# A change to a kernel

A Trainium2 kernel in raw Bass. Each change is traced through the code before it is run; then its result is given, and at the end why.

## The inputs

From the reference program:

~~~python
kernel_name = 'mk_xattn_ffn_d1_seqx_r2_5c1a54'
~~~

The reference program's inputs, by name, type and shape:

~~~text
x: float32 [2, 1024, 2048]
ctx_4096: float32 [2, 2048, 2048]
L0_xattn_x1_scale: float32 [1]
L0_xattn_x1_zp: float32 [1]
L0_xattn_x2_scale: float32 [1]
L0_xattn_x2_zp: float32 [1]
L0_ffn_w_gate: float32 [1024, 2048]
L0_ffn_s_wgate: float32 [1024]
L0_ffn_w_up: float32 [1024, 2048]
L0_ffn_s_wup: float32 [1024]
L0_ffn_w_down: float32 [2048, 1024]
L0_ffn_s_wdown: float32 [2048]
L0_ffn_inv_gate: float32 [2048]
L0_ffn_inv_up: float32 [2048]
L0_ffn_inv_inter: float32 [1024]
~~~

## The kernel

This version passes the check below. Parts that the changes do not touch are left out, as marked.

~~~python
import concourse.bass as bass
from concourse import mybir
from contextlib import ExitStack
EPS = 1e-5
QUANT_FLOOR = 1e-8
INV_QMAX = 1.0 / 127.0
LIMIT = 10.0
CENTRE = 128.0
EXPONENT = 0x7F800000
def build(nc, x, ctx_in, s1_in, z1_in, s2_in, z2_in, w_gate, sw_gate, w_up, sw_up, w_down, sw_down,
          inv_gate, inv_up, inv_inter, out):
    fp32, fp16, bf16 = mybir.dt.float32, mybir.dt.float16, mybir.dt.bfloat16
    u8, i8, u32 = mybir.dt.uint8, mybir.dt.int8, mybir.dt.uint32
    ALU, ACT, AX = mybir.AluOpType, mybir.ActivationFunctionType, mybir.AxisListType
    ds = bass.ds
    B, M, D = x.shape
    I = w_gate.shape[0]
    P = 128
    NT = B * M // P
    TB = NT // B
    KT = D // P
    KI = I // P
    CW = 512
    NCH = D // CW
    BLK = 4
    G1 = NT * NCH
    XR = 6
    CS = 5
    QUADS = B * NCH * 4
    LASTROW = NT // BLK * NCH - 1
# ... lines 31 to 33 left out
    x2_d = nc.dram_tensor("x2_scratch", (NT * P, D), fp32).ap()
    qi_d = nc.dram_tensor("qi_scratch", (NT * P, I), fp16).ap()
    whi_d = nc.dram_tensor("w_hi_scratch", (I, D), fp16).ap()
    wlo_d = nc.dram_tensor("w_lo_scratch", (I, D), fp16).ap()
    rs_d = nc.dram_tensor("row_scales", (2 * I + D,), fp32).ap()
    with ExitStack() as stack:
        base = (nc.sbuf_base + 63) // 64 * 64
        KB = 1024
        def at(name, kb, shape, dt):
            return nc.alloc_sbuf_tensor_at(name, shape, dt, offset=base + int(kb * KB))
        def sem(name):
            return stack.enter_context(nc.semaphore(name))
        slots_c = at("ctx_slots", 0, [P, 8, KT, CW], fp16)
        slots_w = at("gate_up_slots", 0, [P, 8, KT, 2, CW // 2], fp16)
        slots_d = at("down_slots", 0, [P, 8, KI, 2, CW], fp16)
        X = at("x_tiles", 80, [P, XR, D], fp32)
        Z = 128
        cst = at("ctx_stage", Z, [P, 2, 4, CW], fp32)
        cst_more = [at("ctx_stage2", 64, [P, 4, CW], fp32), at("ctx_stage3", 72, [P, 4, CW], fp32)]
        wst = [at("w_stage0", Z + 16, [P, D], fp32), at("w_stage1", Z, [P, D], fp32)]
        whi = [at("w_hi0", Z + 24, [P, D], fp16), at("w_hi1", Z + 8, [P, D], fp16)]
        wlo = [at("w_lo0", Z + 12, [P, D], fp16), at("w_lo1", Z + 74, [P, D], fp16)]
        wjunk = [at("w_abs_junk0", Z + 24, [P, D], bf16), at("w_abs_junk1", Z + 8, [P, D], bf16)]
        q1T = at("q1T", Z + 28, [P, XR, KT, P], fp16)
        colb = at("col_bias", Z + 52, [P, CS, CW], fp32)
        xq = [at("x_q16_even", Z + 62, [P, D], fp16), at("x_q16_odd", Z + 74, [P, D], fp16)]
        xi8 = at("x_i8", Z + 66, [P, D], i8)
        acc = at("ctx_colacc", Z + 68, [P, 4, CW], fp16)
        cu8 = at("ctx_u8", Z + 72, [P, 4, CW], u8)
        swgu_b = at("gate_up_scales_b", Z, [P, 4, CW], fp32)
        gu = at("gate_and_up", Z + 8, [P, 2, CW], fp32)
        invi_b = at("inv_inter_b", Z + 12, [P, I], fp32)
        inter = at("inter_bf16", Z + 24, [P, I], bf16)
        qi8 = at("qi_i8", Z + 24, [P, I], i8)
        qi16 = at("qi_f16", Z + 26, [P, I], fp16)
        QT = [at("qT_even", Z + 28, [P, 2, KT, P], fp16), at("qT_odd", Z + 16, [P, 2, KT, P], fp16)]
# ... lines 70 to 75 left out
        q16 = at("q_f16", Z + 74, [P, D], fp16)
        tmp = at("down_tmp", Z, [P, 4, CW], fp32)
        qiT = at("qiT", Z + 36, [P, XR, KI, P], fp16)
        swd_b = at("down_scale_b", Z + 52, [P, NCH, CW], fp32)
        dst = [at("d_stage0", Z + 62, [P, I], fp32), at("d_stage1", Z + 70, [P, I], fp32)]
        dhi = [at("d_hi0", Z + 66, [P, I], fp16), at("d_hi1", Z + 74, [P, I], fp16)]
# ... lines 82 to 87 left out
        def small(n):
            used[0] += n
            assert used[0] <= 384
            return smalls[:, used[0] - n:used[0]]
# ... lines 92 to 101 left out
        z1c = small(1)
        cbs, rta, rtb = small(1), small(1), small(1)
        sw = small(2 * KI + KT)
        swa = small(2 * KI + KT)
        wsum, wsc, wisc = small(2), small(2), small(1)
        amax, rq = small(1), small(1)
        sgu = small(4)
        si, si_now = small(NT), small(1)
        ps = stack.enter_context(nc.psum_tensor("ps", [P, 8, CW], fp32))
        params_in, sw_in, setup = sem("params_in"), sem("sw_in"), sem("setup")
        scalars_ready, const_ready = sem("scalars_ready"), sem("const_ready")
        x_loaded = [sem(f"x_loaded{i}") for i in range(XR)]
        mv_ready, ln_ready, x_quantised, xq_ready = sem("mv_ready"), sem("ln_ready"), sem("x_quantised"), sem("xq_ready")
        q1t_ready = [sem(f"q1t_ready{i}") for i in range(BLK)]
        x2_stored = [sem(f"x2_stored{i}") for i in range(BLK)]
        c_loaded = [sem(f"c_loaded{i}") for i in range(4)]
        c_quant, c_cast = sem("c_quant"), sem("c_cast")
        acc_step, acc_ready, colsum_done, colbias_ready = sem("acc_step"), sem("acc_ready"), sem("colsum_done"), sem("colbias_ready")
        pe_done, evac_done, xadj_done = sem("pe_done"), sem("evac_done"), sem("xadj_done")
        pool_chain, stats_ready = sem("pool_chain"), sem("stats_ready")
        w_loaded = [sem("w_loaded0"), sem("w_loaded1")]
        hi_moved = [sem("hi_moved0"), sem("hi_moved1")]
        lo_moved = [sem("lo_moved0"), sem("lo_moved1")]
        hi_kept, lo_kept = sem("hi_kept"), sem("lo_kept")
        kept_hi_moved = [sem("kept_hi_moved0"), sem("kept_hi_moved1")]
        kept_lo_moved = [sem("kept_lo_moved0"), sem("kept_lo_moved1")]
        swa_ready = sem("swa_ready")
        wsum_ready, wsc_step, wsc_ready = sem("wsum_ready"), sem("wsc_step"), sem("wsc_ready")
        hi_ready, lo_ready = sem("hi_ready"), sem("lo_ready")
        rs_stored = sem("rs_stored")
        invg_in, invu_in, invi_in = sem("invg_in"), sem("invu_in"), sem("invi_in")
# ... lines 133 to 144 left out
        out_stored = [sem(f"out_stored{s}") for s in range(XR)]
        groups = [(g % BLK, g // BLK) for g in range(16)]
        groups += [(BLK + g // 8 * 2 + g % 2, g % 8 // 2) for g in range(16)]
        groups += [(2 * BLK + g % BLK, g // BLK) for g in range(16)]
        groups += [(3 * BLK + g // 4 * 2 + g % 2, g % 4 // 2) for g in range(8)]
        groups += [(3 * BLK + g % BLK, 2 + g // BLK) for g in range(8)]
        chunk_of = [c + NCH * (m // TB) for m, c in groups]
        last_group = {m: max(g for g in range(G1) if groups[g][0] == m) for m in range(NT)}
        chunk_end = [max(g for g in range(G1) if chunk_of[g] == j) + 1 for j in range(B * NCH)]
        quad_at = {}
        for j, at_groups in ((1, (0, 1, 2, 3)), (2, (4, 5, 6, 7)), (3, (8, 9, 10, 11)), (4, (14, 15, 16, 17)),
                             (5, (26, 28, 29, 30)), (6, (31, 32, 33, 34)), (7, (35, 36, 37, 38))):
            for i, g in enumerate(at_groups):
                quad_at[g] = 4 * j + i
        last_add_at = {0: 0, 4: 1, 8: 2, 12: 3, 18: 4, 31: 5, 35: 6, 39: 7}
        stage_of = [q % 4 if q < 16 else q % 2 for q in range(QUADS)]
        before = [max([p for p in range(q) if stage_of[p] == stage_of[q]], default=None) for q in range(QUADS)]
        stages = [cst[:, 0, :, :], cst[:, 1, :, :]] + [stage[:, :, :] for stage in cst_more]
        def quad_in(q):
            return 16 * sum(stage_of[p] == stage_of[q] for p in range(q + 1))
        colsum_at = {0: 0, 4: 1, 8: 2, 12: 3, 21: 4, 32: 5, 36: 6, 40: 7}
        ln_at = {12: 4, 13: 5, 18: 6, 19: 7, 21: 8, 22: 9, 25: 10, 27: 11, 39: 12, 40: 13, 48: 14, 49: 15}
        PAIR = [(4, 7), (0, 3), (1, 2), (5, 6)]
        jobs = [(k, t) for k in (2, 3) for t in range(4)]
        KEPT = len(jobs)
        jobs += [(1, 2), (1, 3), (0, 2), (0, 3), (0, 0), (0, 1), (1, 0), (1, 1)]
        jobs += [(k, t) for k in range(4, 8) for t in range(4)]
        jobs_until = [max(n for n, job in enumerate(jobs) if job[0] == k) + 1 for k in range(8)]
        NJ = 2 * KI
        def w_rows(n):
            part, t = jobs[n]
            if part >= 4:
                return w_down[((part - 4) * 4 + t) * P:((part - 4) * 4 + t + 1) * P, :]
            return (w_gate, w_up)[part % 2][(part // 2 * 4 + t) * P:(part // 2 * 4 + t + 1) * P, :]
        free_at = {3: chunk_end[3], 7: last_group[11] + 1, 4: chunk_end[4], 0: chunk_end[5], 1: chunk_end[6],
                   2: chunk_end[7], 5: G1, 6: G1}
        kept_at = {4 + 4 * n: n for n in range(KEPT)}
        job_at = {41: 8, 42: 9, 50: 10, 51: 11, 53: 12, 55: 13, 57: 14, 59: 15}
        LO_OF = [1] * KEPT + [n % 2 for n in range(KEPT, NJ - 1)] + [0]
        def moves(n):
            return 16 * ((n - KEPT) // 2 + 1)
        D_SLOT, D_FREE = [4, 0, 3, 1], [1, 2, 2, 3]
        FIRST = XR * NCH
        groups3 = [(g % XR, g // XR) for g in range(FIRST)]
        def halves(ap):
            return ap.rearrange("p (a b) -> p a b", a=2)
        def pair(k):
            a, b = PAIR[k]
            return slots_w[:, a:b + 1:b - a, :, :, :]
        def wait_apart(eng, semaphore, value):
            if not isinstance(value, int):
                value = eng.snap(eng.to_reg(value))
                eng.wait_ge(const_ready, 1)
            eng.wait_ge(semaphore, value)
        block = stack.enter_context(nc.Block())
        @block.sync
        def _(sp):
            def load_x(m):
                if m >= XR:
                    sp.wait_ge(x2_stored[(m - XR) % BLK], 16 * ((m - XR) // BLK + 1))
                sp.dma_start(X[:, m % XR, :], x_f[m * P:(m + 1) * P, :]).then_inc(x_loaded[m % XR], 16)
            def transpose_x(m):
                sp.wait_ge(xq_ready, m + 1)
                if m >= XR:
                    sp.wait_ge(pe_done, last_group[m - XR] + 1)
                sp.dma_start_transpose(q1T[:, m % XR, :, :], xq[m % 2 if m < BLK else 0][:, :]).then_inc(q1t_ready[m % BLK], 16)
            def store_x2(m):
                sp.wait_ge(evac_done, last_group[m] + 1)
                sp.dma_start(x2_d[m * P:(m + 1) * P, :], X[:, m % XR, :]).then_inc(x2_stored[m % BLK], 16)
# ... lines 214 to 222 left out
            def move_w(n, parts=(0, 1)):
                k, t = jobs[n]
                if n < NJ:
                    slot = PAIR[k][t // 2]
                    sp.wait_ge(pe_done, free_at[slot])
                    if slot >= 5:
                        for m in ((10, 11) if slot == 7 else range(NT - BLK, NT)):
                            sp.wait_ge(x2_stored[m % BLK], 16 * (m // BLK + 1))
                    cols = slice(t % 2 * P, (t % 2 + 1) * P)
                    to = [slots_w[:, slot, :, hl, cols] for hl in range(2)]
                    hi, lo = whi[n % 2], wlo[LO_OF[n]]
                else:
                    slot = D_SLOT[k - 4]
                    sp.wait_ge(pe_done, 2 * G1 - 4 + D_FREE[k - 4])
                    to = [slots_d[:, slot, :, hl, t * P:(t + 1) * P] for hl in range(2)]
                    hi, lo = dhi[n % 2], dlo[n % 2]
                if 0 in parts:
                    sp.wait_ge(hi_ready, n + 1)
                    sp.dma_start_transpose(to[0], hi[:, :]).then_inc(hi_moved[n % 2], 16)
                if 1 in parts:
                    sp.wait_ge(lo_ready, n + 1)
                    sp.dma_start_transpose(to[1], lo[:, :]).then_inc(lo_moved[n % 2], 16)
            def keep_w(n, part):
                ready, kept, buf, to = ((hi_ready, hi_kept, whi[0], whi_d), (lo_ready, lo_kept, wlo[1], wlo_d))[part]
                sp.wait_ge(ready, n + 1)
                sp.dma_start(to[n * P:(n + 1) * P, :], buf[:, :]).then_inc(kept, 16)
            def move_kept(n):
                k, t = jobs[n]
                slot = PAIR[k][t // 2]
                sp.wait_ge(pe_done, free_at[slot])
                if slot >= 5:
                    for m in range(NT - BLK, NT):
                        sp.wait_ge(x2_stored[m % BLK], 16 * (m // BLK + 1))
                sp.wait_ge(hi_kept, 16 * KEPT)
                sp.wait_ge(lo_kept, 16 * KEPT)
                cols = slice(t % 2 * P, (t % 2 + 1) * P)
                for hl, (moved, src) in enumerate(((kept_hi_moved, whi_d), (kept_lo_moved, wlo_d))):
                    if n >= 2:
                        sp.wait_ge(moved[n % 2], 16 * (n // 2))
                    sp.dma_start_transpose(slots_w[:, slot, :, hl, cols], src[n * P:(n + 1) * P, :])\
                      .then_inc(moved[n % 2], 16)
            def load_x2_first():
                sp.wait_ge(q1t_ready[(NT - 1) % BLK], 16 * (NT // BLK))
                sp.wait_ge(colsum_done, B * NCH)
                sp.wait_ge(c_cast, QUADS)
                sp.wait_ge(x2_stored[0], 16)
                sp.dma_start(bufA[:, :], x2_d[0:P, :]).then_inc(x2_loaded, 16)
                sp.wait_ge(pe_done, last_group[11] + 1)
                sp.dma_start(invg_b[:, :], inv_gate.partition_broadcast(P)).then_inc(invg_in, 16)
            def load_invu_first():
                sp.wait_ge(xadj_done, G1)
                sp.dma_start(bufB[:, :], inv_up.partition_broadcast(P)).then_inc(invu_first, 16)
            def transpose_q(which, t, s):
                wait_apart(sp, q16_ready[which], t + 1)
                if isinstance(t, int) and t == 0:
                    sp.wait_ge(pe_done, G1 - 3 + which)
                else:
                    wait_apart(sp, pe_done, t * 4 + (G1 - 8 + 3 + which))
                sp.dma_start_transpose(QT[s][:, which, :, :], q16[:, :]).then_inc(qT_ready[which][s], 16)
            def load_x2(t):
                wait_apart(sp, q8_ready[0], t)
                sp.dma_start(bufA[:, :], x2_d[ds(t * P, P), :]).then_inc(x2_loaded, 16)
            def store_qi(t):
                wait_apart(sp, qi16_ready, t + 1)
                sp.dma_start(qi_d[ds(t * P, P), :], qi16[:, :]).then_inc(qi_stored, 16)
            events = []
            for m in range(NT):
                events.append((last_group[m] + 1.3, store_x2, (m,)))
                if m + XR < NT:
                    events.append((last_group[m] + 2.8, load_x, (m + XR,)))
            for g, m in ln_at.items():
                events.append((g + 2.3, transpose_x, (m,)))
            for g, n in job_at.items():
                slot = PAIR[jobs[n][0]][jobs[n][1] // 2]
                events.append((max(g + 1.7, free_at[slot] + (1.5 if slot == 7 else 0) + n * 0.01), move_w, (n, (0,))))
                events.append((max(g + 2.5, free_at[slot] + (1.5 if slot == 7 else 0) + n * 0.01), move_w, (n, (1,))))
            for g, n in kept_at.items():
                events.append((g + 5.35, keep_w, (n, 0)))
                events.append((g + 5.4, keep_w, (n, 1)))
            for n in range(2):
                events.append((62.5 + 0.1 * n, move_kept, (n,)))
            events.append((51.8, load_x2_first, ()))
            events.append((52.4, load_invu_first, ()))
            events.append((60.2, load_x2, (1,)))
            events.append((61.1, transpose_q, (0, 0, 0)))
            events.append((63.0, transpose_q, (1, 0, 0)))
            for _, what, which in sorted(events, key=lambda e: e[0]):
                what(*which)
            sp.wait_ge(pe_done, G1)
            sp.dma_start(invu_b[:, :], inv_up.partition_broadcast(P)).then_inc(invu_in, 16)
            for b in range(2):
                sp.wait_ge(lo_moved[b], moves(NJ - 2 + b))
            sp.dma_start(invi_b[:, :], inv_inter.partition_broadcast(P)).then_inc(invi_in, 16)
            for n in range(2, 4):
                move_kept(n)
            transpose_q(0, 1, 1)
            load_x2(2)
            for n in range(4, KEPT):
                move_kept(n)
            transpose_q(1, 1, 1)
            def position2(t, s):
                store_qi(t - 1)
                transpose_q(0, t + 1, 1 - s)
                if not isinstance(t, int) or t + 2 < NT:
                    load_x2(t + 2)
                transpose_q(1, t + 1, 1 - s)
# ... lines 329 to 336 left out
            def slot3(t):
                return t if t < XR else (t - XR) % 5
            def fetch_qi(t):
                q = slot3(t)
                sp.dma_start_transpose(qiT[:, q, :, :], qi_d[t * P:(t + 1) * P, :]).then_inc(qiT_ready[q], 16)
            def fetch_x2(t):
                q = slot3(t)
                sp.dma_start(X[:, q, :], x2_d[t * P:(t + 1) * P, :]).then_inc(x2r_loaded[q], 16)
            def store_out(t):
                q = slot3(t)
                sp.wait_ge(res_ready, FIRST - XR + t + 1 if t < XR else t * NCH + NCH)
                sp.dma_start(out_f[t * P:(t + 1) * P, :], X[:, q, :]).then_inc(out_stored[q], 16)
            sp.wait_ge(xs_ready[1], NT)
# ... lines 350 to 352 left out
            for n in range(NJ + 4, NJ + 7):
                move_w(n)
            sp.wait_ge(pe_done, 2 * G1)
            for t in range(3):
                fetch_x2(t)
# ... lines 358 to 366 left out
            for t in range(NT):
                store_out(t)
                new = t + XR if t < 5 else t + 5
                if t != 5 and new < NT:
                    sp.wait_ge(out_stored[slot3(t)], 16 * (1 if t < XR else 2))
                    fetch_qi(new)
                    fetch_x2(new)
            for q in range(XR):
                sp.wait_ge(out_stored[q], 16 * sum(slot3(t) == q for t in range(NT)))
        @block.scalar
        def _(act):
            act.preload_act_table(ACT.Silu)
            def load_quad(q):
                j, kq = q // 4, q % 4
                if before[q] is not None:
                    act.wait_ge(c_quant, before[q] + 1)
                act.dma_start(stages[stage_of[q]],
                              ctx_f[j // NCH, :, 4 * kq:4 * kq + 4, (j % NCH) * CW:(j % NCH + 1) * CW])\
                   .then_inc(c_loaded[stage_of[q]], 16)
            def cast_quad(q):
                j, kq = q // 4, q % 4
                act.wait_ge(c_quant, q + 1)
                for new in range(QUADS):
                    if before[new] == q:
                        load_quad(new)
                if j >= CS:
                    act.wait_ge(pe_done, chunk_end[j - CS])
                nc.scalar.activation(slots_c[:, j % CS, 4 * kq:4 * kq + 4, :], cu8[:, :, :], ACT.Copy,
                                     bias=-CENTRE).then_inc(c_cast, 1)
            act.dma_start(qp[:, 2:3], s2_in.partition_broadcast(P)).then_inc(params_in, 16)
            act.dma_start(qp[:, 3:4], z2_in.partition_broadcast(P)).then_inc(params_in, 16)
            for q in range(4):
                load_quad(q)
            def quantise_x(m):
                act.wait_ge(ln_ready, m + 1)
                act.wait_ge(x_loaded[m % XR], 16 * (m // XR + 1))
                if m >= 1:
                    act.wait_ge(xq_ready, m)
                nc.scalar.activation(xi8[:, :], X[:, m % XR, :], ACT.Identity, bias=b1[:, m:m + 1],
                                     scale=a1[:, m:m + 1]).then_inc(x_quantised, 1)
                act.wait_ge(x_quantised, m + 1)
                if m >= 2:
                    old = m - 2 if m <= BLK else m - 1
                    act.wait_ge(q1t_ready[old % BLK], 16 * (old // BLK + 1))
                nc.scalar.activation(xq[m % 2 if m < BLK else 0][:, :], xi8[:, :], ACT.Copy,
                                     accum_out=rowsum[:, m:m + 1]).then_inc(xq_ready, 1)
            def col_bias(j, g):
                act.wait_ge(colsum_done, j + 1)
                if j >= CS:
                    act.wait_ge(xadj_done, chunk_end[j - CS])
                nc.scalar.activation(colb[:, j % CS, :], ps[:, (g + 3) % 8, :], ACT.Identity, bias=0.0,
                                     scale=cbs[:, 0:1]).then_inc(colbias_ready, 1)
            def load_w(n):
                if n == NJ or n == NJ + 1:
                    act.wait_ge(xs_ready[1], NT)
                    act.wait_ge(q8_ready[0], NT)
                    act.wait_ge(qT_ready[1][1], 16 * (NT // 2))
                elif n <= KEPT:
                    if n:
                        act.wait_ge(lo_ready, n)
                elif n == KEPT + 1:
                    act.wait_ge(c_quant, QUADS)
                else:
                    act.wait_ge(lo_ready, n - 1)
                stage = wst[0] if n < KEPT else (wst if n < NJ else dst)[n % 2]
                act.dma_start(stage[:, :], w_rows(n)).then_inc(w_loaded[n % 2], 16)
            def split_abs(n):
                b = n % 2
                s = 0 if n < KEPT else b
                stage, junk = (wst[s], wjunk[s]) if n < NJ else (dst[b], djunk[b])
                act.wait_ge(w_loaded[b], 16 * (n // 2 + 1))
                if 1 <= n <= KEPT:
                    act.wait_ge(hi_kept, 16 * n)
                elif n >= KEPT + 2 and n not in (NJ, NJ + 1):
                    act.wait_ge(hi_moved[b], moves(n - 2))
                nc.scalar.activation(junk[:, :], stage[:, :], ACT.Abs, accum_out=wsum[:, b:b + 1]).then_inc(wsum_ready, 1)
            def split_hi(n):
                b = n % 2
                s = 0 if n < KEPT else b
                stage, hi = (wst[s], whi[s]) if n < NJ else (dst[b], dhi[b])
                act.wait_ge(wsc_ready, n + 1)
                nc.scalar.activation(hi[:, :], stage[:, :], ACT.Identity, bias=0.0,
                                     scale=wsc[:, b:b + 1]).then_inc(hi_ready, 1)
            def split_next(n):
                split_hi(n)
                if n + 1 < len(jobs) and n + 1 != NJ:
                    split_abs(n + 1)
                if n + 2 < len(jobs) and n + 2 not in (NJ, NJ + 1):
                    load_w(n + 2)
            def h_bf16(t, s):
                act.wait_ge(ln_ready, t + (NT + 1))
                if not isinstance(t, int) or t >= 1:
                    act.wait_ge(xs_ready[1], t)
                act.wait_ge(x2_loaded, t * 16 + 16)
                nc.scalar.activation(hb[:, :], bufA[:, :], ACT.Identity, bias=b2[:, s:s + 1],
                                     scale=a2[:, s:s + 1]).then_inc(hb_ready, 1)
            def cast_q(which, t, count, s):
                act.wait_ge(q8_ready[which], t + 1)
                if which == 1:
                    act.wait_ge(qT_ready[0][s], count)
                elif not isinstance(t, int) or t >= 1:
                    act.wait_ge(qT_ready[1][1 - s], count)
                nc.scalar.activation(q16[:, :], q8[:, :], ACT.Copy).then_inc(q16_ready[which], 1)
            act.wait_ge(scalars_ready, 1)
            quantise_x(0)
            cast_quad(0)
            cast_quad(1)
            quantise_x(1)
            cast_quad(2)
            cast_quad(3)
            quantise_x(2)
            quantise_x(3)
            for g in range(G1):
                if g in quad_at:
                    cast_quad(quad_at[g])
                if g in colsum_at:
                    col_bias(colsum_at[g], g)
                if g in ln_at:
                    quantise_x(ln_at[g])
                if g - 3 in kept_at:
                    split_hi(kept_at[g - 3])
                if g - 2 in kept_at:
                    split_abs(kept_at[g - 2])
                if g in kept_at:
                    load_w(kept_at[g])
                if g == 39:
                    load_w(KEPT)
                    load_w(KEPT + 1)
                if g == 40:
                    split_abs(KEPT)
                if g in job_at:
                    split_next(job_at[g])
                if g == 54:
                    h_bf16(0, 0)
                if g == 58:
                    act.wait_ge(lo_moved[1], moves(NJ - 3))
                    cast_q(0, 0, 16, 0)
                if g == 61:
                    cast_q(1, 0, 16, 0)
            h_bf16(1, 1)
            cast_q(0, 1, 16, 1)
            def silu(t, half):
                act.wait_ge(evac_done, t * 4 + (G1 + 2 * half + 1))
                nc.scalar.activation(gu[:, 0, :], gu[:, 0, :], ACT.Silu).then_inc(silu_ready, 1)
            def cast_qi(t):
                act.wait_ge(qi8_ready, t + 1)
                if not isinstance(t, int) or t >= 1:
                    act.wait_ge(qi_stored, t * 16)
                nc.scalar.activation(qi16[:, :], qi8[:, :], ACT.Copy).then_inc(qi16_ready, 1)
            def position(t, s, ahead, count):
                silu(t, 0)
                if ahead:
                    h_bf16(t + 1, 1 - s)
                    cast_q(0, t + 1, count, 1 - s)
                silu(t, 1)
                if ahead:
                    cast_q(1, t + 1, count + (16 if s == 1 else 0), 1 - s)
                cast_qi(t)
            silu(0, 0)
# ... lines 526 to 546 left out
        def _(pool):
            steps = [0]
            def link(ins):
                steps[0] += 1
                ins.then_inc(pool_chain, 1)
                pool.wait_ge(pool_chain, steps[0])
            nc.gpsimd.memset(ones[:, :], 1.0).then_inc(const_ready, 1)
            link(nc.gpsimd.memset(nhalf[:, :], -0.5))
            def load_scales():
                for k in range(4):
                    part = (sw_gate, sw_up)[k % 2][k // 2 * CW:(k // 2 + 1) * CW]
                    pool.dma_start(sw[:, 4 * k:4 * k + 4], part.rearrange("(t p) -> p t", p=P),
                                   allow_slow_non_contiguous=True).then_inc(sw_in, 16)
                pool.dma_start(sw[:, 2 * KI:], sw_down.rearrange("(t p) -> p t", p=P),
                               allow_slow_non_contiguous=True).then_inc(sw_in, 16)
            STORED = [2, 3, 0, 1, 4, 5, 6, 7]
            def store_scales(k):
                pool.wait_ge(swa_ready, jobs_until[k])
                if STORED.index(k):
                    pool.wait_ge(rs_stored, 16 * STORED.index(k))
                pool.dma_start(rs_d[k * CW:(k + 1) * CW].rearrange("(t p) -> p t", p=P), swa[:, 4 * k:4 * k + 4],
                               allow_slow_non_contiguous=True).then_inc(rs_stored, 16)
            def spread_scales(k):
                pool.wait_ge(rs_stored, 16 * (STORED.index(k) + 1))
                if k < 4:
                    pool.wait_ge(lo_ready, NJ)
                    to = swgu_b[:, k, :]
                else:
                    pool.wait_ge(q8_ready[1], NT)
                    to = swd_b[:, k - 4, :]
                pool.dma_start(to, rs_d[k * CW:(k + 1) * CW].partition_broadcast(P)).then_inc(sw_b_in[k], 16)
            def ln1_scalars(m):
                pool.wait_ge(mv_ready, m + 1)
                link(nc.gpsimd.tensor_scalar(ptmp[:, :], mv1[:, 2 * m + 1:2 * m + 2], EPS, None, ALU.add))
                link(nc.gpsimd.tensor_tensor(ptmp[:, :], ptmp[:, :], nhalf[:, :], ALU.pow))
                if m >= 1:
                    pool.wait_ge(ln_ready, m)
                link(nc.gpsimd.tensor_scalar(a1[:, m:m + 1], ptmp[:, :], is1[:, 0:1], None, ALU.mult))
                link(nc.gpsimd.tensor_scalar(pneg[:, :], a1[:, m:m + 1], -1.0, None, ALU.mult))
                nc.gpsimd.tensor_scalar(b1[:, m:m + 1], mv1[:, 2 * m:2 * m + 1], pneg[:, 0:1], z1c[:, 0:1],
                                        ALU.mult, ALU.add).then_inc(ln_ready, 1)
            def adjust(g):
                (m, c), j = groups[g], chunk_of[g]
                if c == 0:
                    pool.wait_ge(xq_ready, m + 1)
                    link(nc.gpsimd.tensor_scalar(rterm[:, m:m + 1], rowsum[:, m:m + 1], rta[:, 0:1], rtb[:, 0:1],
                                                 ALU.mult, ALU.add))
                    link(nc.gpsimd.tensor_scalar(X[:, m % XR, :], X[:, m % XR, :], 1.0, rterm[:, m:m + 1],
                                                 ALU.mult, ALU.add))
                pool.wait_ge(colbias_ready, j + 1)
                part = X[:, m % XR, c * CW:(c + 1) * CW]
                nc.gpsimd.tensor_tensor(part, part, colb[:, j % CS, :], ALU.add).then_inc(xadj_done, 1)
            pool.wait_ge(scalars_ready, 1)
            for m in range(BLK):
# ... lines 601 to 638 left out
            def gate_up_scales():
                for k in STORED[:4]:
                    store_scales(k)
                for k in range(4):
                    spread_scales(k)
                pool.wait_ge(invu_in, 16)
            smooth(1, 1, gate_up_scales)
            with pool.Fori(1, NT // 2) as p:
                for s in range(2):
                    smooth(p * 2 + s, s)
            def residual(g, q, c, buf, count):
                pool.wait_ge(evac_done, g + (2 * G1 + 1))
                pool.wait_ge(x2r_loaded[q], count)
                part = X[:, q, c * CW:(c + 1) * CW]
                nc.gpsimd.tensor_tensor(part, part, tmp[:, buf, :], ALU.add).then_inc(res_ready, 1)
            for k in (4, 5):
                store_scales(k)
# ... lines 656 to 667 left out
        def _(dve):
            n_setup = [0]
            def link(ins):
                n_setup[0] += 1
                ins.then_inc(setup, 1)
                dve.wait_ge(setup, n_setup[0])
# ... lines 674 to 684 left out
            def quant_quad(q):
                dve.wait_ge(c_loaded[stage_of[q]], quad_in(q))
                if q >= 1:
                    dve.wait_ge(c_cast, q)
                nc.vector.tensor_scalar(cu8[:, :, :], stages[stage_of[q]], is2[:, 0:1], qp[:, 3:4],
                                        ALU.mult, ALU.add).then_inc(c_quant, 1)
            def col_add(q):
# ... lines 692 to 700 left out
                else:
                    dve.wait_ge(acc_step, 2 * j + kq - 1)
                    ins = nc.vector.tensor_tensor(acc[:, :, :], acc[:, :, :], part, ALU.add)
                ins.then_inc(acc_ready if kq == 3 else acc_step, 1)
            def row_stats(src, mv, n):
                if not isinstance(n, int) or n >= 1:
                    dve.wait_ge(mv_ready, n)
                for c in range(NCH):
                    ins = nc.vector.bn_stats(stats[:, 6 * c:6 * c + 6], src[:, c * CW:(c + 1) * CW])
                ins.then_inc(stats_ready, 1)
                wait_apart(dve, stats_ready, n + 1)
                nc.vector.bn_aggr(mv, stats[:, :]).then_inc(mv_ready, 1)
            def ln1_stats(m):
                dve.wait_ge(x_loaded[m % XR], 16 * (m // XR + 1))
                row_stats(X[:, m % XR, :], mv1[:, 2 * m:2 * m + 2], m)
            def evacuate(g):
                m, c = groups[g]
                dve.wait_ge(pe_done, g + 1)
                dve.wait_ge(xadj_done, g + 1)
                part = X[:, m % XR, c * CW:(c + 1) * CW]
                nc.vector.scalar_tensor_tensor(part, ps[:, g % 8, :], s12[:, 0:1], part,
                                               ALU.mult, ALU.add).then_inc(evac_done, 1)
            def split_scale(n):
                b, col = n % 2, 4 * jobs[n][0] + jobs[n][1]
                power = wsc[:, b:b + 1]
                dve.wait_ge(wsum_ready, n + 1)
                if n >= 2:
                    dve.wait_ge(lo_ready, n - 1)
                nc.vector.tensor_scalar(power, wsum[:, b:b + 1], 1e-30, None, ALU.max).then_inc(wsc_step, 1)
                dve.wait_ge(wsc_step, 3 * n + 1)
                nc.vector.tensor_scalar(power.bitcast(u32), power.bitcast(u32), EXPONENT, EXPONENT,
                                        ALU.bitwise_and, ALU.bitwise_xor).then_inc(wsc_step, 1)
                dve.wait_ge(wsc_step, 3 * n + 2)
                nc.vector.tensor_scalar(power, power, 8192.0, None, ALU.mult).then_inc(wsc_ready, 1)
                dve.wait_ge(wsc_ready, n + 1)
                if n >= 1:
                    dve.wait_ge(swa_ready, n)
                nc.vector.reciprocal(wisc[:, :], power).then_inc(wsc_step, 1)
                dve.wait_ge(wsc_step, 3 * n + 3)
                nc.vector.tensor_tensor(swa[:, col:col + 1], sw[:, col:col + 1], wisc[:, :], ALU.mult)\
                  .then_inc(swa_ready, 1)
            def split_lo(n):
                b = n % 2
                s = 0 if n < KEPT else b
                stage, hi, lo = (wst[s], whi[s], wlo[LO_OF[n]]) if n < NJ else (dst[b], dhi[b], dlo[b])
                dve.wait_ge(hi_ready, n + 1)
                if n == 0:
                    dve.wait_ge(q1t_ready[BLK - 1], 16)
                elif n < NJ:
                    for m in [m for m in range(n) if LO_OF[m] == LO_OF[n]][-1:]:
                        if m < KEPT:
                            dve.wait_ge(lo_kept, 16 * KEPT if n >= KEPT else 16 * n)
                        else:
                            dve.wait_ge(lo_moved[m % 2], moves(m))
                elif n >= NJ + 2:
                    dve.wait_ge(lo_moved[b], moves(n - 2))
                nc.vector.scalar_tensor_tensor(lo[:, :], stage[:, :], wsc[:, b:b + 1], hi[:, :],
                                               ALU.mult, ALU.subtract).then_inc(lo_ready, 1)
            def split_next(n):
                split_lo(n)
                if n + 1 < len(jobs) and n + 1 != NJ:
                    split_scale(n + 1)
            def quantise(which, t, s, first):
                buf = (bufA, bufB)[which]
                scale = sgu[:, 2 * s + which:2 * s + which + 1]
                dve.wait_ge(xs_ready[which], t + 1)
                nc.vector.tensor_reduce(amax[:, :], buf[:, :], AX.X, ALU.max, apply_absolute_value=True)\
                  .then_inc(q_step, 1)
                dve.wait_ge(q_step, first + 1)
                if not isinstance(t, int) or t >= 2:
                    dve.wait_ge(evac_done, t * 4 + (G1 - 4))
                nc.vector.tensor_scalar(scale, amax[:, :], INV_QMAX, QUANT_FLOOR, ALU.mult, ALU.max).then_inc(q_step, 1)
                dve.wait_ge(q_step, first + 2)
                if which == 1:
                    dve.wait_ge(q8_ready[0], t + 1)
                elif isinstance(t, int) and t == 1:
                    dve.wait_ge(q8_ready[1], 1)
                elif not isinstance(t, int) or t >= 2:
                    dve.wait_ge(qi8_ready, t - 1)
                nc.vector.reciprocal(rq[:, :], scale).then_inc(q_step, 1)
                dve.wait_ge(q_step, first + 3)
                if which == 1:
                    dve.wait_ge(q16_ready[0], t + 1)
                elif not isinstance(t, int) or t >= 1:
                    dve.wait_ge(q16_ready[1], t)
                nc.vector.tensor_scalar(q8[:, :], buf[:, :], rq[:, 0:1], None, ALU.mult).then_inc(q8_ready[which], 1)
            ln1_stats(0)
            quant_quad(0)
# ... lines 789 to 791 left out
            col_add(1)
            quant_quad(3)
            col_add(2)
            ln1_stats(2)
            ln1_stats(3)
            for g in range(G1):
                if g in quad_at:
                    quant_quad(quad_at[g])
                    if quad_at[g] % 4:
                        col_add(quad_at[g] - 1)
                if g in last_add_at:
                    col_add(last_add_at[g] * 4 + 3)
                evacuate(g)
                if g in ln_at:
                    ln1_stats(ln_at[g])
                if g == 6:
                    dve.wait_ge(sw_in, 16 * 5)
                if g - 3 in kept_at:
                    split_lo(kept_at[g - 3])
                if g - 2 in kept_at:
                    split_scale(kept_at[g - 2])
                if g == 40:
                    split_scale(KEPT)
                if g in job_at:
                    split_next(job_at[g])
                if g == 53:
                    dve.wait_ge(x2_loaded, 16)
                    row_stats(bufA, mv2[:, 0:2], NT)
                if g == 57:
                    quantise(0, 0, 0, 0)
                if g == 59:
                    quantise(1, 0, 0, 3)
            def ln2_stats(t, s):
                dve.wait_ge(x2_loaded, t * 16 + 16)
                row_stats(bufA, mv2[:, 2 * s:2 * s + 2], t + NT)
            def evac_gate(t, s, half):
                if half == 1:
                    dve.wait_ge(ev_step, t * STEPS + 2)
                elif not isinstance(t, int) or t >= 1:
                    dve.wait_ge(qi8_ready, t)
                dve.wait_ge(pe_done, t * 4 + (G1 + 2 * half + 1))
                if isinstance(t, int) and t == 0:
                    dve.wait_ge(sw_b_in[2 * half], 16)
                nc.vector.scalar_tensor_tensor(gu[:, 0, :], ps[:, 4 * s + 2 * half, :], sgu[:, 2 * s:2 * s + 1],
                                               swgu_b[:, 2 * half, :], ALU.mult, ALU.mult)\
                  .then_inc(evac_done, 1)
            STEPS = 7
            def evac_up(t, s, half):
                first = t * STEPS + 2 * half
                dve.wait_ge(pe_done, t * 4 + (G1 + 2 * half + 2))
                if isinstance(t, int) and t == 0:
                    dve.wait_ge(sw_b_in[2 * half + 1], 16)
# ... lines 844 to 850 left out
                if half == 0 and (not isinstance(t, int) or t >= 1):
                    dve.wait_ge(qi16_ready, t)
                nc.vector.tensor_scalar(inter[:, half * CW:(half + 1) * CW], gu[:, 0, :], LIMIT, -LIMIT,
                                        ALU.min, ALU.max).then_inc(ev_step, 1)
            def quant_inter(t, q_steps, q_readers):
# ... lines 856 to 870 left out
            def position(t, s, ahead):
                evac_gate(t, s, 0)
                if ahead:
                    ln2_stats(t + 1, 1 - s)
                evac_up(t, s, 0)
                if ahead:
                    quantise(0, t + 1, 1 - s, t * 7 + 6)
                evac_gate(t, s, 1)
                if ahead:
                    quantise(1, t + 1, 1 - s, t * 7 + 9)
                evac_up(t, s, 1)
                quant_inter(t, t * 7 + (13 if ahead else 7), t + (2 if ahead else 1))
            ln2_stats(1, 1)
            quantise(0, 1, 1, 6)
# ... lines 885 to 909 left out
            quant_inter(NT - 1, (NT - 1) * 7 + 7, NT)
            def down(g, t, c, buf, bank):
                dve.wait_ge(pe_done, g + (2 * G1 + 1))
                if not isinstance(g, int) or g >= 4:
                    dve.wait_ge(res_ready, g - 3)
                nc.vector.scalar_tensor_tensor(tmp[:, buf, :], ps[:, bank, :],
                                               si[:, ds(t, 1)], swd_b[:, c, :], ALU.mult, ALU.mult).then_inc(evac_done, 1)
# ... lines 917 to 928 left out
        def _(pe):
            def group1(bank, qslot, slot):
                for k in range(KT):
                    last = nc.tensor.matmul(ps[:, ds(bank, 1), :], q1T[:, qslot, k, :],
                                            slots_c[:, ds(slot, 1), k, :], start=(k == 0), stop=(k == KT - 1))
                last.then_inc(pe_done, 1)
            def colsum(chunk, bank):
                pe.wait_ge(acc_ready, chunk + 1)
                for q in range(4):
                    last = nc.tensor.matmul(ps[:, ds(bank, 1), :], ones[:, :], acc[:, q, :],
                                            start=(q == 0), stop=(q == 3))
                last.then_inc(colsum_done, 1)
# ... lines 941 to 955 left out
            def two_tiles(first, m, chunk, bank):
                for i in range(2):
                    pe.wait_ge(evac_done, first + (i - 7))
                    pe.wait_ge(q1t_ready[(m + i) % BLK], 16 * (m // BLK) + 16)
                    group1(bank + i, (m + i) % XR, chunk % CS)
# ... lines 961 to 982 left out
            def part_ready(k):
                for b in range(2):
                    if jobs_until[k] <= KEPT:
                        pe.wait_ge(kept_hi_moved[b], 8 * jobs_until[k])
                        pe.wait_ge(kept_lo_moved[b], 8 * jobs_until[k])
                    else:
                        pe.wait_ge(hi_moved[b], 8 * (jobs_until[k] - KEPT))
                        pe.wait_ge(lo_moved[b], 8 * (jobs_until[k] - KEPT))
            with pe.Fori(0, NT // 2) as p:
                for s in range(2):
                    t = p * 2 + s
                    for part in range(4):
                        which, weights = part % 2, pair(part)
                        part_ready(part)
                        pe.wait_ge(qT_ready[which][s], p * 16 + 16)
                        pe.wait_ge(evac_done, t * 4 + (G1 - 8 + part + 1))
                        for k in range(KT):
                            for hl in range(2):
                                last = nc.tensor.matmul(halves(ps[:, 4 * s + part, :]), QT[s][:, which, k, :],
                                                        weights[:, :, k, hl, :],
                                                        start=(k == 0 and hl == 0), stop=(k == KT - 1 and hl == 1))
                        last.then_inc(pe_done, 1)
            def group3(bank, q, c):
                for k in range(KI):
                    for hl in range(2):
                        last = nc.tensor.matmul(ps[:, bank, :], qiT[:, q, k, :], slots_d[:, D_SLOT[c], k, hl, :],
                                                start=(k == 0 and hl == 0), stop=(k == KI - 1 and hl == 1))
                last.then_inc(pe_done, 1)
            for g in range(FIRST):
                m, c = groups3[g]
# ... lines 1013 to 1024 left out
_INS = ['x', 'ctx_4096', 'L0_xattn_x1_scale', 'L0_xattn_x1_zp', 'L0_xattn_x2_scale', 'L0_xattn_x2_zp',
        'L0_ffn_w_gate', 'L0_ffn_s_wgate', 'L0_ffn_w_up', 'L0_ffn_s_wup', 'L0_ffn_w_down', 'L0_ffn_s_wdown',
        'L0_ffn_inv_gate', 'L0_ffn_inv_up', 'L0_ffn_inv_inter']
def kernel(**inputs):
# ... lines 1029 to 1034 left out
    for name in _INS:
        a = _np.ascontiguousarray(inputs[name])
        arrays[f"in_{name}"] = a
        args.append(nc.dram_tensor(f"in_{name}", a.shape, _mybir.dt.from_np(a.dtype), kind="ExternalInput").ap())
    out = nc.dram_tensor("out_x", inputs["x"].shape, _mybir.dt.float32, kind="ExternalOutput").ap()
# ... lines 1040 to 1043 left out
~~~

## The check

Each version is built for the chip and then run in the instruction-level simulator with its race detector on. The run must end, and the outputs must be finite and agree with the reference within bounds. A version can fail by a data race, a semaphore race, a deadlock, NaN or inf, wrong values, a read of memory that it has not written, or a refusal by the build. The simulator fills memory that was never written with NaN and refuses most reads of bytes that still belong to an earlier tile.

## Change 1, to the kernel above

~~~diff
--- before.py
+++ after.py
@@ -49,7 +49,8 @@
         X = at("x_tiles", 80, [P, XR, D], fp32)
         Z = 128
         cst = at("ctx_stage", Z, [P, 2, 4, CW], fp32)
-        cst_more = [at("ctx_stage2", 64, [P, 4, CW], fp32), at("ctx_stage3", 72, [P, 4, CW], fp32)]
+        cst_more = [at("ctx_stage2", 64, [P, 4, CW], fp32), at("ctx_stage3", 72, [P, 4, CW], fp32),
+                    at("ctx_stage4", 48, [P, 4, CW], fp32), at("ctx_stage5", 56, [P, 4, CW], fp32)]
         wst = [at("w_stage0", Z + 16, [P, D], fp32), at("w_stage1", Z, [P, D], fp32)]
         whi = [at("w_hi0", Z + 24, [P, D], fp16), at("w_hi1", Z + 8, [P, D], fp16)]
         wlo = [at("w_lo0", Z + 12, [P, D], fp16), at("w_lo1", Z + 74, [P, D], fp16)]
@@ -114,7 +115,7 @@
         mv_ready, ln_ready, x_quantised, xq_ready = sem("mv_ready"), sem("ln_ready"), sem("x_quantised"), sem("xq_ready")
         q1t_ready = [sem(f"q1t_ready{i}") for i in range(BLK)]
         x2_stored = [sem(f"x2_stored{i}") for i in range(BLK)]
-        c_loaded = [sem(f"c_loaded{i}") for i in range(4)]
+        c_loaded = [sem(f"c_loaded{i}") for i in range(6)]
         c_quant, c_cast = sem("c_quant"), sem("c_cast")
         acc_step, acc_ready, colsum_done, colbias_ready = sem("acc_step"), sem("acc_ready"), sem("colsum_done"), sem("colbias_ready")
         pe_done, evac_done, xadj_done = sem("pe_done"), sem("evac_done"), sem("xadj_done")
@@ -157,13 +158,13 @@
             for i, g in enumerate(at_groups):
                 quad_at[g] = 4 * j + i
         last_add_at = {0: 0, 4: 1, 8: 2, 12: 3, 18: 4, 31: 5, 35: 6, 39: 7}
-        stage_of = [q % 4 if q < 16 else q % 2 for q in range(QUADS)]
+        stage_of = [q % 4 if q < 16 else q % 2 if q < 24 else (0, 1, 4, 5)[q % 4] for q in range(QUADS)]
         before = [max([p for p in range(q) if stage_of[p] == stage_of[q]], default=None) for q in range(QUADS)]
         stages = [cst[:, 0, :, :], cst[:, 1, :, :]] + [stage[:, :, :] for stage in cst_more]
         def quad_in(q):
             return 16 * sum(stage_of[p] == stage_of[q] for p in range(q + 1))
         colsum_at = {0: 0, 4: 1, 8: 2, 12: 3, 21: 4, 32: 5, 36: 6, 40: 7}
-        ln_at = {12: 4, 13: 5, 18: 6, 19: 7, 21: 8, 22: 9, 25: 10, 27: 11, 39: 12, 40: 13, 48: 14, 49: 15}
+        ln_at = {12: 4, 13: 5, 19: 6, 20: 7, 22: 8, 23: 9, 28: 10, 29: 11, 38: 12, 39: 13, 49: 14, 50: 15}
         PAIR = [(4, 7), (0, 3), (1, 2), (5, 6)]
         jobs = [(k, t) for k in (2, 3) for t in range(4)]
         KEPT = len(jobs)
@@ -178,8 +179,8 @@
             return (w_gate, w_up)[part % 2][(part // 2 * 4 + t) * P:(part // 2 * 4 + t + 1) * P, :]
         free_at = {3: chunk_end[3], 7: last_group[11] + 1, 4: chunk_end[4], 0: chunk_end[5], 1: chunk_end[6],
                    2: chunk_end[7], 5: G1, 6: G1}
-        kept_at = {4 + 4 * n: n for n in range(KEPT)}
-        job_at = {41: 8, 42: 9, 50: 10, 51: 11, 53: 12, 55: 13, 57: 14, 59: 15}
+        kept_at = {10 + 4 * n: n for n in range(KEPT)}
+        job_at = {44: 8, 45: 9, 51: 10, 52: 11, 54: 12, 56: 13, 58: 14, 60: 15}
         LO_OF = [1] * KEPT + [n % 2 for n in range(KEPT, NJ - 1)] + [0]
         def moves(n):
             return 16 * ((n - KEPT) // 2 + 1)
@@ -242,10 +243,6 @@
                 if 1 in parts:
                     sp.wait_ge(lo_ready, n + 1)
                     sp.dma_start_transpose(to[1], lo[:, :]).then_inc(lo_moved[n % 2], 16)
-            def keep_w(n, part):
-                ready, kept, buf, to = ((hi_ready, hi_kept, whi[0], whi_d), (lo_ready, lo_kept, wlo[1], wlo_d))[part]
-                sp.wait_ge(ready, n + 1)
-                sp.dma_start(to[n * P:(n + 1) * P, :], buf[:, :]).then_inc(kept, 16)
             def move_kept(n):
                 k, t = jobs[n]
                 slot = PAIR[k][t // 2]
@@ -296,13 +293,10 @@
                 slot = PAIR[jobs[n][0]][jobs[n][1] // 2]
                 events.append((max(g + 1.7, free_at[slot] + (1.5 if slot == 7 else 0) + n * 0.01), move_w, (n, (0,))))
                 events.append((max(g + 2.5, free_at[slot] + (1.5 if slot == 7 else 0) + n * 0.01), move_w, (n, (1,))))
-            for g, n in kept_at.items():
-                events.append((g + 5.35, keep_w, (n, 0)))
-                events.append((g + 5.4, keep_w, (n, 1)))
             for n in range(2):
                 events.append((62.5 + 0.1 * n, move_kept, (n,)))
-            events.append((51.8, load_x2_first, ()))
-            events.append((52.4, load_invu_first, ()))
+            events.append((52.6, load_x2_first, ()))
+            events.append((53.0, load_invu_first, ()))
             events.append((60.2, load_x2, (1,)))
             events.append((61.1, transpose_q, (0, 0, 0)))
             events.append((63.0, transpose_q, (1, 0, 0)))
@@ -380,6 +374,8 @@
                 j, kq = q // 4, q % 4
                 if before[q] is not None:
                     act.wait_ge(c_quant, before[q] + 1)
+                elif q >= 16:
+                    act.wait_ge(pe_done, chunk_end[3])
                 act.dma_start(stages[stage_of[q]],
                               ctx_f[j // NCH, :, 4 * kq:4 * kq + 4, (j % NCH) * CW:(j % NCH + 1) * CW])\
                    .then_inc(c_loaded[stage_of[q]], 16)
@@ -430,6 +426,11 @@
                     act.wait_ge(lo_ready, n - 1)
                 stage = wst[0] if n < KEPT else (wst if n < NJ else dst)[n % 2]
                 act.dma_start(stage[:, :], w_rows(n)).then_inc(w_loaded[n % 2], 16)
+            def keep_w(n):
+                act.wait_ge(hi_ready, n + 1)
+                act.dma_start(whi_d[n * P:(n + 1) * P, :], whi[0][:, :]).then_inc(hi_kept, 16)
+                act.wait_ge(lo_ready, n + 1)
+                act.dma_start(wlo_d[n * P:(n + 1) * P, :], wlo[1][:, :]).then_inc(lo_kept, 16)
             def split_abs(n):
                 b = n % 2
                 s = 0 if n < KEPT else b
@@ -483,25 +484,30 @@
                     col_bias(colsum_at[g], g)
                 if g in ln_at:
                     quantise_x(ln_at[g])
+                if g == 32:
+                    load_quad(26)
+                    load_quad(27)
                 if g - 3 in kept_at:
                     split_hi(kept_at[g - 3])
                 if g - 2 in kept_at:
                     split_abs(kept_at[g - 2])
+                if g - 4 in kept_at:
+                    keep_w(kept_at[g - 4])
                 if g in kept_at:
                     load_w(kept_at[g])
-                if g == 39:
+                if g == 42:
                     load_w(KEPT)
                     load_w(KEPT + 1)
-                if g == 40:
+                if g == 43:
                     split_abs(KEPT)
                 if g in job_at:
                     split_next(job_at[g])
-                if g == 54:
+                if g == 56:
                     h_bf16(0, 0)
-                if g == 58:
+                if g == 60:
                     act.wait_ge(lo_moved[1], moves(NJ - 3))
                     cast_q(0, 0, 16, 0)
-                if g == 61:
+                if g == 62:
                     cast_q(1, 0, 16, 0)
             h_bf16(1, 1)
             cast_q(0, 1, 16, 1)
@@ -804,22 +810,22 @@
                 evacuate(g)
                 if g in ln_at:
                     ln1_stats(ln_at[g])
-                if g == 6:
+                if g == 12:
                     dve.wait_ge(sw_in, 16 * 5)
                 if g - 3 in kept_at:
                     split_lo(kept_at[g - 3])
                 if g - 2 in kept_at:
                     split_scale(kept_at[g - 2])
-                if g == 40:
+                if g == 43:
                     split_scale(KEPT)
                 if g in job_at:
                     split_next(job_at[g])
-                if g == 53:
+                if g == 55:
                     dve.wait_ge(x2_loaded, 16)
                     row_stats(bufA, mv2[:, 0:2], NT)
-                if g == 57:
+                if g == 59:
                     quantise(0, 0, 0, 0)
-                if g == 59:
+                if g == 61:
                     quantise(1, 0, 0, 3)
             def ln2_stats(t, s):
                 dve.wait_ge(x2_loaded, t * 16 + 16)
~~~

### Trace

1. The diff in order.
- `cst_more` gains `ctx_stage4` (48 KiB) and `ctx_stage5` (56 KiB), 8 KiB each.
- `c_loaded` grows from 4 to 6.
- `stage_of` sends q ≥ 24 to (0, 1, 4, 5).
- `ln_at`, `kept_at` and `job_at` get new group numbers.
- `keep_w` moves from SP events to ACT.
- `load_x2_first` and `load_invu_first` go to 52.6 and 53.0.
- `load_quad` gains a `pe_done` wait.
- ACT loads quads 26 and 27 at g = 32.
- Fixed points on ACT and DVE shift.

2. Geometry. The group list gives NT = 16, NCH = 4, D = 2048, KT = 16, G1 = 64. One `slots_c` slot is 16·512·2 = 16 KiB, so slot 3 is 48 to 64 KiB, exactly the two new stages. X starts at 80. No new space is claimed beyond slot 3.

3. Stage maps. Stage 4 holds q = 26, 30 and stage 5 holds 27, 31. `before[26]` and `before[27]` are None; `before[30]` = 26, `before[31]` = 27, `before[24]` = 22, `before[28]` = 24. `cast_quad` never loads 26 or 27, and the g = 32 block does. Stage 4 wants 16, then 32; the second load waits `c_quant` ≥ 27, so one load is in flight per semaphore. `stages` has six entries in matching order.

4. Can the load of 26 overwrite chunk 3 in slot 3? Chunk 3 is last used at groups 30 and 31, so `chunk_end[3]` = 32 and `act.wait_ge(pe_done, chunk_end[3])` covers PE. DVE's column sums of chunk 3 feed `acc_ready`, which colsum waits for; `col_add` is partly left out, but its last chunk-3 call is at g = 12, and group 31 needs evacuations near 24. Chunk 8 does not exist, so no later cast enters slot 3.

5. Can weights enter slot 3 while quads 30 and 31 are unread? Jobs 8 and 9 go to `PAIR[1][1]` = 3, with `free_at[3]` = 32 only. ACT runs `load_w(KEPT + 1)` at g = 42, which waits `c_quant` ≥ 32, and `split_hi(8)` comes at g = 44. `move_w(8)` waits `hi_ready` ≥ 9, hence all quantisation. The low half waits `lo_ready` ≥ 9, further on. This closes it.

6. Does ACT at g = 32 hang? It first runs `cast_quad(25)` (DVE quant at 32), `col_bias(5)`, then waits `pe_done` 32. Group 31 needs tile 7 (ACT 20) and early evacuations. DVE's quant 26 is at g = 33, after the load is issued. DVE `split_scale(5)` at 32 waits for ACT `split_abs(5)`, later in the same ACT iteration; PE needs neither. No cycle.

7. Kept jobs, n = 0..7: load at 10+4n, abs and scale at 12+4n, hi and lo at 13+4n, keep at 14+4n. `split_abs(n)` waits `hi_kept` 16n, and `keep_w(n-1)` was issued at 10+4n. `split_lo(n)` waits `lo_kept` 16n likewise. At g = 14 keep precedes `load_w(1)`; `load_w` waits `lo_ready` n, which DVE reached at g = 13. For n = 7, keep is at 42, just before `load_w(8)`. Each semaphore has one store in flight. The first `split_scale` is at 12, after the `sw_in` wait at 12. The whi and wlo sources are SBUF and the targets DRAM, legal from ACT.

8. `ln_at`. Tiles 6, 7 (19, 20) are needed at groups 24, 25; tiles 8 and 9 (22, 23) at 32, 33; 10 and 11 (28, 29) at 34, 35; 12, 13 (38, 39) at 48, 49; 14, 15 (49, 50) at 52, 53. X loads precede: tile 10's event is 24.8, tile 14's 46.8. `quantise_x(11)` at 29 needs transpose 10 (event 30.3), and no earlier SP event needs a later ACT step. The tile 15 transpose at 52.3 still precedes `load_x2_first` at 52.6.

9. Late jobs. SP order: 10 hi 52.7, invu 53.0, 10 lo 53.5, 11 at 53.7 and 54.5, 12 at 55.7 and 56.5, 13 at 57.7 and 58.5, 14 at 59.7 and 60.5, 15 at 61.7 and 62.5. `split_abs(12)` at ACT 52 needs move 10 hi, behind `load_x2_first`, whose waits (tile 15, colsums, casts, `x2_stored[0]`, group 47) are met earlier. `split_lo(12)` at DVE 54 needs move 10 lo, behind `xadj_done` 64; the printed `adjust` depends on X, `xq_ready` and `colbias_ready`, and on PE only through them, at earlier groups.

10. Suspicion: on ACT at g = 60 `split_next(15)` now precedes `act.wait_ge(lo_moved[1], moves(NJ - 3))`. Job 15 also increments `lo_moved[1]`; formerly ACT waited for 48 before making hi 15. Nothing in `split_lo(15)` waits for job 13's low move, and the Trainium skill's DMA page says two DMAs in flight on one semaphore can let a wait pass early. Could 13 and 15 mix, also under PE's `part_ready(0)` wait of 48?

11. SP closes it. `transpose_q(0, 0, 0)` at 61.1 waits `q16_ready[0]` ≥ 1, produced by `cast_q(0, 0, 16, 0)` after the wait for 48. Move 15 comes at 61.7 and 62.5, so its increment is issued only after 13 landed.

12. Does that order make a cycle? `cast_q` needs lo 13 (58.5) and `q8_ready[0]` (DVE 59). `load_x2(1)` at 60.2 also needs only that. `split_lo(15)` at DVE 60 needs lo 14 (60.5, before 61.1). `cast_q(1)` at ACT 62 needs the 61.1 transpose and DVE 61. All go forward. q16 overlies wlo1, whose last job is 13, so the same wait protects it.

13. Pool's loop is left out in part, and `smooth` too. DVE's first x2 statistics move from 53 to 55 and `h_bf16` from 54 to 56. If pool waited for these before its last adjusts, a cycle would arise. The printed lines do not show such placement; `load_invu_first` requires all 64 adjusts before inv_up can arrive, which fits the smoothing coming after them. This stays the residual risk.

14. Weighing: no printed line gives a certain fault. The riskiest new access is the context load into slot 3, closed by `pe_done` 32 before and `c_quant` 32 through `load_w(KEPT + 1)` after; the `lo_moved[1]` order is held by SP's event at 61.1. The forecast is a pass, with a deadlock through pool's unseen placement as the main alternative.

Verdict before the run: it passes the check (chance of passing: 77 in 100).

### Result

The version passed the check.

## Why change 1 passed

A near version deadlocked:

~~~text
DeadlockException: Deadlock detected!
simulate(): machine quiescent with 9 timeline(s) still parked — deadlock:
  Core 0: SP waits for an instruction of its own.
  The program has branches, so an instruction said to be still to come may never run.
  Core 0: SP is stuck at I-209 (EventSemaphore, just before kernel.py:266): q1t_ready3 (Sem118) is 48 and must be >= 64. SP I-216 (DmaTransposeAnt, kernel.py:211) would add 16, but comes 5 instructions after this wait, on the same engine.
[cut]
~~~

From that version to this one:

~~~diff
--- before.py
+++ after.py
@@ -296,6 +296,6 @@
             for n in range(2):
                 events.append((62.5 + 0.1 * n, move_kept, (n,)))
-            events.append((51.8, load_x2_first, ()))
-            events.append((52.4, load_invu_first, ()))
+            events.append((52.6, load_x2_first, ()))
+            events.append((53.0, load_invu_first, ()))
             events.append((60.2, load_x2, (1,)))
             events.append((61.1, transpose_q, (0, 0, 0)))
@@ -503,10 +503,10 @@
                 if g in job_at:
                     split_next(job_at[g])
-                if g == 54:
+                if g == 56:
                     h_bf16(0, 0)
-                if g == 58:
+                if g == 60:
                     act.wait_ge(lo_moved[1], moves(NJ - 3))
                     cast_q(0, 0, 16, 0)
-                if g == 61:
+                if g == 62:
                     cast_q(1, 0, 16, 0)
             h_bf16(1, 1)
@@ -821,10 +821,10 @@
                 if g in job_at:
                     split_next(job_at[g])
-                if g == 53:
+                if g == 55:
                     dve.wait_ge(x2_loaded, 16)
                     row_stats(bufA, mv2[:, 0:2], NT)
-                if g == 57:
+                if g == 59:
                     quantise(0, 0, 0, 0)
-                if g == 59:
+                if g == 61:
                     quantise(1, 0, 0, 3)
             def ln2_stats(t, s):
~~~

The rule comes from the code: SP issues its events in sorted order, and a wait at the front holds everything behind it. `load_x2_first` waits `sp.wait_ge(q1t_ready[(NT - 1) % BLK], 16 * (NT // BLK))`, which is `q1t_ready3` ≥ 64. Tiles 3, 7 and 11 give 48; only tile 15's transpose gives the last 16, and SP issues that one too.

The change moves tile 15 in `ln_at` from 49 to 50, so `transpose_x` moves from 51.3 to 52.3. The near version kept `events.append((51.8, load_x2_first, ()))`, so the wait sorted ahead of its own producer. The message states exactly this: the semaphore is 48, must be ≥ 64, and the transpose that adds 16 comes later on the same engine. The kernel before the change was protected by 51.3 < 51.8. This version is kept right by `events.append((52.6, load_x2_first, ()))`, since 52.3 < 52.6.

The later ACT and DVE positions are not part of the cycle named. Whether the 52.6 line alone would pass with the old ones is not run.

The new context stages in slot 3 are held by `act.wait_ge(pe_done, chunk_end[3])`, 32, before the load, and by `load_w(KEPT + 1)`'s wait for 32 quantisations before weights enter.

On a chip. No chip run of this version is shown, and a pass in the simulator leaves that open.

The trace in hindsight. The forecast was right. Step 8 decided it: the "tile 15 transpose at 52.3 still precedes" the wait at 52.6, exactly the order the near version lacked. Steps 4 and 5 close the reuse of slot 3 with real waits, and steps 10 to 12 close the `lo_moved[1]` mixing through SP's order at 61.1 and 62.5. The final weighing ranked the slot 3 load as riskiest, although the near run broke in the SP order. Step 13 rested on left-out pool lines, and step 4 partly on the left-out body of `col_add`; the pass settles the feared pool cycle for the simulated run.

To carry over. When a change shifts the group numbers that generate an engine's sorted events, recompute every fixed event time on that queue, and check that each wait still sorts after the same-engine instruction that feeds its semaphore.
